# A change to a kernel

A Trainium2 kernel in raw Bass. Each change is traced through the code before it is run; then its result is given, and at the end why.

## The inputs

From the reference program:

~~~python
kernel_name = 'mk_decoder_postln_d1_seqx_r4_97d4a1'
~~~

The reference program's inputs, by name, type and shape:

~~~text
x: float32 [32, 128, 1024]
ctx_4096: float32 [32, 128, 1024]
L0_attn_wq: float32 [1024, 1024]
L0_attn_wk: float32 [256, 1024]
L0_attn_wv: float32 [256, 1024]
L0_attn_wo: float32 [1024, 1024]
L0_xattn_weight: float32 [128, 128, 3]
L0_ffn_A: float32 [8, 16, 1024]
L0_ffn_B: float32 [8, 1024, 16]
L0_ffn_Wr: float32 [8, 1024]
L0_ffn_br: float32 [8]
~~~

## The kernel

This version passes the check below. Parts that the changes do not touch are left out, as marked.

~~~python
from contextlib import ExitStack
import numpy as np
import concourse.bass as bass
from concourse import mybir
F32 = mybir.dt.float32
F32R = mybir.dt.float32r
ALU = mybir.AluOpType
ACT = mybir.ActivationFunctionType
AX = mybir.AxisListType
B, S, D = 32, 128, 1024
P = 128
KT = D // P
HEADS, KVH, DH = 32, 8, 32
NU = 2
# ... lines 15 to 18 left out
BANK = 512
KV = KVH * DH
NG = 3
SLOTS = NG * KT
# ... lines 23 to 26 left out
LN_EPS = 1e-5
COS_EPS = 1e-8
MASKED = 1e30
TAPS = 3
# ... lines 31 to 39 left out
def after(t, per, k):
    return t * per + k
# ... lines 42 to 47 left out
def valid(t):
    return not isinstance(t, int) or 0 <= t < B
def at_step(t, n):
    return isinstance(t, int) and t == n
def steps(eng, step, first, last, lead, tail):
    lo, hi = first + lead, last - tail + 1
    assert lo % 2 == 0 and hi % 2 == 0
    for t in range(first, lo):
        step(t, t % 2)
    with eng.Fori(lo // 2, hi // 2) as i:
        step(i * 2, 0)
        step(i * 2 + 1, 1)
    for t in range(hi, last + 1):
        step(t, t % 2)
def later_weights(weights):
    lo = weights[:, NG * KT * BANK:2 * NG * KT * BANK]
    both = weights[:].rearrange("p (l m) -> p l m", l=2)
    rest = KT * D + D
    return (both[:, :, 0:KT * D].rearrange("p l (t n) -> p l t n", t=KT),
            both[:, :, KT * D:rest],
            lo[:, rest:rest + 2 * TAPS * P].rearrange("p (l n) -> p l n", l=2))
def build(nc, xT, x, ctx_in, wqkv, wo, wx, wa, wb, br, rope, mask, ident, out):
# ... lines 70 to 72 left out
    with ExitStack() as both:
        weights = both.enter_context(nc.sbuf_tensor("weights", [P, 2 * NG * KT * BANK], F32R))
        raw = both.enter_context(nc.sbuf_tensor("raw", [P, 2, D], F32))
        halves = both.enter_context(nc.sbuf_tensor("halves", [P, 2, 2, KT, S], F32R))
        wo_ps = [both.enter_context(nc.psum_tensor(f"wo_ps{n}", [P, BANK], F32)) for n in range(2)]
        xn0 = both.enter_context(nc.sbuf_tensor("xn0", [P, D], F32))
        kept = both.enter_context(nc.sbuf_tensor("kept", [P, D // 4 + BANK], F32))
        att = both.enter_context(nc.sbuf_tensor("att", [P, TAPS, D], F32))
        handoff = (
            xn0, [both.enter_context(nc.semaphore(f"xn_in{n}")) for n in range(2)],
            [both.enter_context(nc.semaphore(f"o_in{n}")) for n in range(2)],
            both.enter_context(nc.semaphore("o_hi")),
            both.enter_context(nc.semaphore("o_lo")),
            both.enter_context(nc.semaphore("wo_done")),
            [both.enter_context(nc.semaphore(f"ot_out{n}")) for n in range(NU)],
            both.enter_context(nc.semaphore("ot_read")),
            both.enter_context(nc.semaphore("sim_made")),
            both.enter_context(nc.semaphore("sim_out")),
            both.enter_context(nc.semaphore("added0")),
            both.enter_context(nc.semaphore("counted0")),
            both.enter_context(nc.sbuf_tensor("y0", [P, D], F32)),
            both.enter_context(nc.sbuf_tensor("stats0", [P, 2, 6], F32)),
# ... lines 95 to 101 stand in the diff
        with ExitStack() as ctx:
            part2(nc, ctx, weights, raw, halves, wo_ps, handoff, x, wa, br, ident, ot_dram, sim_dram, out)
def part1(nc, ctx, weights, raw, halves, wo_ps, handoff, xT, ctx_in, wqkv, wo, wx, wb,
          rope, mask, ident, x, ot_dram, cs_dram, sim_dram):
    def sb(name, shape, dt=F32):
        return ctx.enter_context(nc.sbuf_tensor(name, shape, dt))
    def ps(name):
        return ctx.enter_context(nc.psum_tensor(name, [P, BANK], F32))
    def sem(name):
        return ctx.enter_context(nc.semaphore(name))
    w_sb = weights[:].rearrange("p (l g t n) -> p l g t n", l=2, g=NG, t=KT)
# ... lines 113 to 119 stand in the diff
    zero = sb("zero", [P, 1])
    rot1 = sb("rot1", [P, 2, BANK])
    rot2 = y0[:].rearrange("p (r n) -> p r n", r=2)
    qn = (xn0[:, BANK:D], xn0[:, 0:BANK])
    kx = [rot1[:, r, KV:BANK] for r in range(2)]
    v_new = sb("v_new", [P, 2, KV])
    v_t = sb("v_t", [P, 2, KV])
    qt = sb("qt", [P, NU, BANK])
    kt = sb("kt", [P, 2, KV])
    sm = sb("sm", [P, 2, BANK])
    smin = sb("smin", [P, 2, NI])
    pexp = sb("pexp", [P, 2, BANK])
    psum_row = sb("psum_row", [P, 2, NI])
    prec = sb("prec", [P, 2, NI])
    pn = sb("pn", [P, 2, BANK])
    blocks = sb("blocks", [P, NU, QB, NJ, NI, SB])
    pt = sb("pt", [P, NU, QB, NJ, NI, SB])
    ot = sb("ot", [P, NU, BANK])
    ctx_t = sb("ctx_t", [P, (CB + 1) * S])
    sq = xn1
# ... lines 140 to 149 left out
    set_up = sem("set_up")
# ... lines 151 to 154 left out
    qkv_done = sem("qkv_done")
# ... lines 156 to 194 left out
    PIECES = NG * GP
    HD = D // 2
    block = ctx.enter_context(nc.Block())
# ... lines 198 to 201 left out
    def w_piece(n, part):
        return w_sb[:, part, n // GP, (n % GP) * WK:(n % GP + 1) * WK, :]
# ... lines 204 to 206 left out
    landing = [raw[:, 1], ctx_t[:, 0:D], raw[:, 0]]
# ... lines 208 to 218 left out
        wait(eng, later_lo[by], sum((m in BY_POOL) == by for m in range(n + 1)))
    QD = D // 4
    HALF_QD = QD // 2
    right, ot_last = kept
    ot_first = xn0[:, BANK:D]
    def sim_parts(late):
        rows = slice(4 * FIRST, P) if late else slice(0, 4 * FIRST)
        flat = nb if late else att[:].rearrange("p k d -> p (k d)")
# ... lines 227 to 232 left out
    def _(sp):
# ... lines 234 to 242 left out
        def move_v(t, par):
            wait(sp, pv_done, after(t - 2, NU, NU))
            wait(sp, rope_read, after(t, NG, 1))
            sp.dma_start(v_t[:, par], v_new[:, par]).then_inc(v_in, 16)
        def move_p(a, u):
            if at_step(a, 0):
                sp.wait_ge(set_up, 3)
# ... lines 250 to 266 left out
        def load_later(n):
# ... lines 268 to 272 left out
            elif n == 2:
                wait(sp, o_lo, 2)
# ... lines 275 to 283 left out
        def load_o(t):
# ... lines 285 to 289 left out
            sp.dma_start(raw[:, t], ot_dram[t]).then_inc(o_in[t], 16)
        def load_third_o():
# ... lines 292 to 294 left out
            sp.dma_start(raw[:, 0], ot_dram[2]).then_inc(o_in[0], 16)
# ... lines 296 to 304 left out
        def store_zeros():
            sp.wait_ge(set_up, 1)
# ... lines 307 to 309 left out
        def store_sims(late):
# ... lines 311 to 316 left out
            sp.dma_start(sim_row(sim_dram, 2, 0, first, count), to_own).then_inc(own_out, 16)
# ... lines 318 to 329 left out
        def step(t, par):
# ... lines 331 to 386 left out
            if at_step(t, EARLY + 6):
                sp.wait_ge(own_out, 16)
                sp.wait_ge(sim_out, 16 * 6)
                start_att(sp, att, att_in[0], sim_dram, 0, 0, D)
            if at_step(t, B - 1):
                load_later(4)
                sp.dma_start(xn1[:], x[1]).then_inc(xn_in[1], 16)
# ... lines 394 to 396 left out
    def _(pe):
        def project(t, par, g, k):
            if g == 0 and k == 0:
                wait(pe, x_lo, after(t, 2, 2))
            if k == 0:
                wait(pe, rope_read, after(t, NG, g - 1))
# ... lines 403 to 407 left out
            if k == KT - 1:
                mm.then_inc(qkv_done, 1)
        def turn_k(t, par):
            wait(pe, roped, after(t, NG, 1))
# ... lines 412 to 415 left out
        def turn_q(t, u):
            wait(pe, roped, after(t, NG, 2 + u))
# ... lines 418 to 447 left out
        def project_out(t, n, k):
            if n == 0 and k == 0:
                wait(pe, o_lo, 2 * (t + 1))
            if t == 0 and n == 0:
                later_done(pe, k)
            if t == 0 and k == 0:
                wait(pe, rope_read, after(B - 1, NG, n + 2))
            if t == 1 and k == 0:
                wait(pe, added0, n + 1)
            for m, (ol, wl) in enumerate(((0, 0), (0, 1), (1, 0))):
                mm = pe.matmul(wo_ps[n][:], halves[:, t, ol, k], wo_sb[:, wl, k, n * BANK:(n + 1) * BANK],
                               start=(k == 0 and m == 0), stop=(k == KT - 1 and m == 2))
            if k == KT - 1:
                mm.then_inc(wo_done, 1)
        def step(t, par):
            a, b, c = t - 1, t - 2, t - 3
            if at_step(t, 0):
                pe.wait_ge(set_up, 2)
                for _ in range(WARM):
# ... lines 467 to 502 left out
    def _(dve):
        def rotate(t, par, g):
# ... lines 505 to 508 left out
            wait(dve, qkv_done, after(t, NG, g + 1))
            wait(dve, roped, after(t, NG, g - 1))
# ... lines 511 to 514 left out
            dve.tensor_tensor(o1, q3, cos, ALU.mult)
# ... lines 516 to 519 left out
            ins = dve.tensor_tensor(o2.rearrange("p h (z d) -> p h z d", z=2), swapped, sin, ALU.mult)
# ... lines 521 to 524 left out
        def mask_min(a, c):
# ... lines 526 to 529 left out
            for i in range(NI):
                ins = dve.tensor_tensor_reduce(sm[:, c % 2, i * P:(i + 1) * P], s_ps[i][:, j * P:(j + 1) * P],
                                               mask_t[:], 1.0, 3e38, ALU.add, ALU.min, smin[:, c % 2, i:i + 1])
# ... lines 533 to 543 left out
                          ).then_inc(turned, 1)
        def low_later(n):
            dve.wait_ge(later_hi, n + 1)
            for src, hi, lo in later_parts(n):
                ins = dve.tensor_tensor(lo, src, hi.bitcast(F32), ALU.subtract)
            ins.then_inc(later_lo[0], 1)
        def sum_neighbours(t):
            wait(dve, nb_done, after(t, 2, 2))
            wait(dve, cs_out, after(t, 16, 0))
            dve.tensor_reduce(csum[:, 1], nb[:].rearrange("p (j s) -> p j s", s=S), AX.X, ALU.add).then_inc(summed, 1)
        def neighbours_of_second():
            dve.wait_ge(c_in, 16 * 2)
            dve.wait_ge(summed, 1)
            dve.tensor_tensor(nb[:], ctx_t[:, 0:D], ctx_t[:, S:S + D], ALU.mult).then_inc(nb_done, 2)
        def add_first(half):
            cols = slice(half * BANK, (half + 1) * BANK)
            dve.wait_ge(wo_done, half + 1)
            dve.wait_ge(xn_in[0], 16)
            dve.wait_ge(roped, NG * B)
# ... lines 563 to 568 stand in the diff
            dve.tensor_scalar(norm, sums, COS_EPS * COS_EPS, None, ALU.max).then_inc(cs_bound, 1)
        def invert_norms(late, lo, hi):
            norm = sim_parts(late)[2][:, lo:hi]
            dve.wait_ge(root, late + 1)
            dve.reciprocal(norm, norm).then_inc(cos_step, 1)
        def pair_norms(late):
            norm, to_right, to_own = sim_parts(late)[2:5]
            dve.wait_ge(cos_step, 4 * late + 2)
            dve.tensor_tensor(to_right, norm[:, 0:QD], norm[:, 1:QD + 1], ALU.mult).then_inc(cos_step, 1)
            dve.tensor_tensor(to_own, norm[:, 0:QD], norm[:, 0:QD], ALU.mult).then_inc(cos_step, 1)
        def cosines(late):
            sums, mults, _, to_right, to_own = sim_parts(late)
            dve.wait_ge(cos_step, 4 * late + 3)
            dve.tensor_tensor(to_right, to_right, mults, ALU.mult).then_inc(sim_made, 1)
            dve.wait_ge(cos_step, 4 * late + 4)
            dve.tensor_tensor(to_own, to_own, sums[:, 0:QD], ALU.mult).then_inc(sim_made, 1)
        for n in range(PIECES):
            dve.wait_ge(w_hi, n + 1)
            dve.tensor_tensor(w_piece(n, 1), stage(n), w_piece(n, 0).bitcast(F32), ALU.subtract).then_inc(w_lo, 1)
# ... lines 588 to 592 left out
        def step(t, par):
            a, b = t - 1, t - 2
            if at_step(t, 0):
                dve.wait_ge(x_hi, 2)
                dve.tensor_tensor(xs[:, 1, 1], xraw[:, 1], xs[:, 1, 0].bitcast(F32), ALU.subtract).then_inc(x_lo, 2)
                return
            for p in range(NC):
# ... lines 600 to 619 left out
                if p > 0 and valid(a):
                    invert(a, p - 1)
                if at_step(t, 1) and p == 1:
                    sum_neighbours(0)
                if p == 3 and valid(t) and not at_step(t, 1) or at_step(t, 1) and p == 6:
                    sum_neighbours(t)
                if p < BEHIND and valid(b):
                    turn_p(b, NC - BEHIND + p)
                if p >= BEHIND and valid(a):
                    turn_p(a, p - BEHIND)
                if p == 2 and valid(t):
                    rotate(t, par, 0)
                if at_step(t, B - 1) and p in (4, 7):
                    low_later((p - 4) // 3 * 2)
                if at_step(t, B) and p == 3:
                    bound_sums(True)
                if at_step(t, B) and p in (2, 4, 5):
                    low_later(p + 2)
                if at_step(t, B) and p == 7:
# ... lines 639 to 648 stand in the diff
        def high_x(t, par):
            wait(act, x_in[par], arrivals(t, par))
            wait(act, qkv_done, after(t - 2, NG, NG))
            nc.scalar.copy(xs[:, par, 0], xraw[:, par]).then_inc(x_hi, 1)
        def square(t):
            wait(act, c_in, after(t, 16, 16))
            wait(act, cs_out, after(t, 16, 0))
            for j in range(CB):
                cols = slice(j * S, (j + 1) * S)
                ins = nc.scalar.activation(sq[:, cols], ctx_t[:, cols], ACT.Square, accum_out=csum[:, 0, j:j + 1])
            ins.then_inc(sq_done, 1)
        def copy_q(t, u):
            wait(act, q_turned, after(t, NU, u + 1))
            wait(act, scored, after(t - 1, NU, u + 1))
            nc.scalar.copy(qt[:, u], turn_ps[:]).then_inc(qt_in, 1)
        def copy_k(t, par):
            wait(act, k_turned, after(t, 1, 1))
            wait(act, scored, after(t - 2, NU, NU))
            nc.scalar.copy(kt[:, par], turn_ps[:, 0:KV]).then_inc(kt_in, 1)
# ... lines 668 to 676 left out
        def read_ot(a, u):
            wait(act, pv_done, after(a, NU, u + 1))
            if at_step(a, B - 1):
                if u == 0:
                    act.wait_ge(added0, 2)
                nc.scalar.copy((ot_first, ot_last)[u], pv_ps[:]).then_inc(ot_read, 1)
                return
            wait(act, ot_out[u], after(a, 16, 0))
            nc.scalar.copy(ot[:, u], pv_ps[:]).then_inc(ot_read, 1)
# ... lines 686 to 692 left out
        def high_later(n):
            act.wait_ge(qkv_done, after(B - 1, NG, min(n // (KT // 2), 2) + 1))
            parts = later_parts(n)
            arrived = [m for m in range(n + 1) if lands(m) == lands(n)]
            act.wait_ge(later_in[lands(n)], 16 * sum(len(later_parts(m)) for m in arrived))
            for src, hi, _ in parts:
                ins = nc.scalar.copy(hi, src)
            ins.then_inc(later_hi, 1)
        high_x(0, 0)
        for n in range(PIECES):
            act.wait_ge(w_in[n % STAGES], 16 * (n // STAGES + 1))
            nc.scalar.copy(w_piece(n, 0), stage(n)).then_inc(w_hi, 1)
        def load_fourth_o():
            act.wait_ge(o_lo, 4)
            for u in range(NU):
                act.wait_ge(ot_out[u], 16 * 4)
            act.dma_start(raw[:, 1], ot_dram[3]).then_inc(o_in[1], 16)
        def take_root(late):
            norm = sim_parts(late)[2]
# ... lines 712 to 720 stand in the diff
                copy_k(0, 0)
                high_x(1, 1)
                square(0)
                copy_q(0, 0)
                return
            if valid(t) and not at_step(t, 1):
                square(t)
            for p in range(NC):
                if p == 7 and at_step(t, LAST):
                    move_last_row()
                if p == 3 and valid(a):
                    copy_q(a, 1)
                if p == 2 and valid(t + 1):
                    high_x(t + 1, 1 - par)
                if p == 3 and valid(c) and not at_step(t, LAST):
                    read_ot(c, 1)
                if p == 5 and valid(b) and not at_step(t, LAST):
                    read_ot(b, 0)
                if p == 7 and at_step(t, LAST):
# ... lines 740 to 745 stand in the diff
                    read_ot(b, 1)
                if p == 6 and valid(t):
                    copy_k(t, par)
                if p == 7 and valid(t):
                    copy_q(t, 0)
                if valid(a):
                    exponent(a, p)
                if at_step(t, 1) and p == 3:
                    square(1)
                if at_step(t, B - 1):
                    if p == 2:
                        high_out(0)
                    if p in (3, 4):
                        high_later(p - 3)
                    if p in (5, 6):
                        high_later(p - 3)
                if at_step(t, B):
                    if p == 1:
# ... lines 764 to 766 left out
                    if p == 6:
                        high_out(1)
# ... lines 769 to 772 left out
    def _(pool):
        def low_x(t, par, half):
            k = slice(half * KT // 2, (half + 1) * KT // 2)
            wait(pool, x_hi, after(t, 1, 1))
            pool.tensor_tensor(xs[:, par, 1, k], xraw[:, par, k], xs[:, par, 0, k].bitcast(F32),
                               ALU.subtract).then_inc(x_lo, 1)
        def neighbour(t, half):
            lo, hi = half * HD, (half + 1) * HD
            wait(pool, c_in, after(t, 16, 16))
            wait(pool, summed, after(t - 1, 1, 1))
            pool.tensor_tensor(nb[:, lo:hi], ctx_t[:, lo:hi], ctx_t[:, lo + S:hi + S], ALU.mult).then_inc(nb_done, 1)
        def add_k(t, par):
            r = par % 2
            wait(pool, rope_read, after(t, NG, 1))
            wait(pool, k_turned, after(t - 1, 1, 1))
            pool.tensor_tensor(kx[par], rot1[:, r, 0:KV], rot2[:, r, 0:KV], ALU.add).then_inc(roped, 1)
        def add_q(t, par, u):
            r = (par + 1 + u) % 2
            wait(pool, rope_read, after(t, NG, 2 + u))
            wait(pool, q_turned, after(t - 1, NU, u + 1))
            pool.tensor_tensor(qn[u][:], rot1[:, r], rot2[:, r], ALU.add).then_inc(roped, 1)
        def scale(a, c):
            wait(pool, inverted, after(a, NC, c + 1))
            wait(pool, turned, after(a, NC, c - 1))
# ... lines 797 to 804 stand in the diff
            pool.wait_ge(later_hi, n + 1)
            for src, hi, lo in later_parts(n):
                ins = pool.tensor_tensor(lo, src, hi.bitcast(F32), ALU.subtract)
            ins.then_inc(later_lo[1], 1)
        def low_out(t, half):
            cols = slice(half * HD, (half + 1) * HD)
            pool.wait_ge(o_hi, t + 1)
            hi, lo = (halves[:, t, part].rearrange("p t s -> p (t s)")[:, cols] for part in range(2))
            pool.tensor_tensor(lo, raw[:, t, cols], hi.bitcast(F32), ALU.subtract).then_inc(o_lo, 1)
        def step(t, par):
            a, b = t - 1, t - 2
            if at_step(t, 0):
                add_k(0, 0)
                pool.wait_ge(w_lo, PIECES - STAGES + STAGES // 2)
                pool.memset(pt[:], 0.0).then_inc(set_up, 1)
                add_q(0, 0, 0)
                neighbour(0, 0)
                neighbour(0, 1)
                return
            for p in range(NC):
# ... lines 825 to 829 left out
                    add_q(a, 1 - par, 1)
                if p == 0 and valid(b):
                    scale(b, NC - 1)
                if p > 0 and valid(a):
                    scale(a, p - 1)
                if p in (2, 3) and valid(t + 1):
                    low_x(t + 1, 1 - par, p - 2)
                if at_step(t, 1) and p in (6, 7):
                    neighbour(2, p - 6)
                if p in (5, 7) and valid(t + 1) and not at_step(t, 1):
                    neighbour(t + 1, (p - 5) // 2)
                if at_step(t, B - 1):
                    if p in (3, 4):
                        low_out(0, p - 3)
                    if p in (6, 7):
                        low_later(1 + 2 * (p - 6))
                if at_step(t, B) and p in (3, 6):
                    low_later(p + 2)
                if at_step(t, B) and p == 7:
# ... lines 849 to 854 stand in the diff
    cols, width = slice(lo, hi), hi - lo
    for (first, last), row in zip(RUNS, (0, 2, 3)):
        sp.dma_start(att[first:last, :, cols],
                     sim_dram[t, row, cols].unsqueeze(0).unsqueeze(0).broadcast_to([last - first, TAPS, width])
                     ).then_inc(arrived, 16)
    rows = sim_dram[t, 0:TAPS, cols]
    both_edges = bass.AP(tensor=rows.tensor, offset=rows.offset, ap=[[2 * (D + SIM_PAD), 2]] + [list(d) for d in rows.ap])
    sp.dma_start(att[EDGES[0]:EDGES[1] + 1:EDGES[1] - EDGES[0], :, cols], both_edges).then_inc(arrived, 16)
def sim_row(sim_dram, n, shift, first, count):
    row = sim_dram[first, n, 0:1]
    return bass.AP(tensor=row.tensor, offset=row.offset + shift,
                   ap=[[len(SIM_TABLE) * (D + SIM_PAD), count], [D // 4, 4], [1, D // 4]])
def part2(nc, ctx, weights, raw, halves, wo_ps, handoff, x, wa, br, ident, ot_dram, sim_dram, out):
    def sb(name, shape, dt=F32):
        return ctx.enter_context(nc.sbuf_tensor(name, shape, dt))
    def ps(name):
        return ctx.enter_context(nc.psum_tensor(name, [P, BANK], F32))
    def sem(name):
        return ctx.enter_context(nc.semaphore(name))
    wo_sb, wb_sb, wx_sb = later_weights(weights)
    wx_sb = wx_sb.rearrange("p l (k o) -> p l k o", k=TAPS)
# ... lines 876 to 882 stand in the diff
    y3 = sb("y3", [P, D])
    x1 = sb("x1", [P, 2, D + 2])
    prod = sb("prod", [P, PB, BANK])
    prods = sb("prods", [P, PB, 2, BANK], F32R)
    late = sb("late", [P, 2, 2, D])
    xt = sb("xt", [P, KT, S])
    wa_t = sb("wa_t", [P, KT * LOWW])
    br_t = sb("br_t", [P, H])
    id_t = sb("id2_t", [P, P])
    part_t = oraw[:, 1, BANK:BANK + P]
    logit = sb("logit", [P, H])
    nmax = sb("nmax", [P, 1])
    gate = sb("gate", [P, H])
    gsum = sb("gsum", [P, 1])
# ... lines 897 to 906 stand in the diff
    ffn_ps = [ps("ffn_ps0"), ps("ffn_ps1")]
    consts_in = sem("consts2_in")
# ... lines 909 to 917 stand in the diff
    prod_lo = sem("prod_lo")
    last_lo = sem("last_lo")
    part_made = sem("part_made")
    first_normed = sem("first_normed")
    late_normed = sem("late_normed")
    xt_late = sem("xt_late")
    scaled_out = sem("scaled_out")
    summed_out = sem("summed_out")
    conv_done = sem("conv_done")
    x2_turned = sem("x2_turned")
    xt_in = sem("xt_in")
    low_done = sem("low_done")
    low_step = sem("low_step")
    gate_in = sem("gate_in")
    gate_done = sem("gate_done")
    gated_done = sem("gated_done")
    low_turned = sem("low_turned")
    lt_hi = sem("lt_hi")
# ... lines 936 to 942 stand in the diff
    LEAD, TAIL = 6, 5
    UNITS = 2 * TAPS
    SLOTS2 = 2 * KT
    CONV_AT = (13, 13, 13, 20, 20, 20)
    FIRST_CONV_AT = (15, 16, 17, 18, 19, 20)
    LOWCHAIN = 2
    WARM = 8
    def ffn_place(t):
        return wo_ps if at_step(t, B - 2) else conv_ps if at_step(t, B - 1) else ffn_ps
    def ffn_out(t):
        return ffn_ps if at_step(t, B - 2) else ffn_place(t)
    def third(t):
        return 0 if at_step(t, B - 2) else 1 if at_step(t, B - 1) else 2
    def third_added(t, half):
        return after(t - 2 if at_step(t, B - 1) else t, 2, half + 1)
    def third_y(t):
        return yz[1] if at_step(t, B - 1) else y3
    def conv_at(t):
# ... lines 961 to 963 left out
    def lt_home(t, part):
        return os_t[:, 1, 1, part] if at_step(t, B - 1) else lt[:, part]
# ... lines 966 to 970 left out
    def prods_home(t, m, part):
        if own_home(t, m):
            both = os_t[:, (m - PB) // 2, (m - PB) % 2].rearrange("p t s -> p (t s)")
            return both[:, part * BANK:(part + 1) * BANK]
        return prods[:, m % PB, part]
    block = ctx.enter_context(nc.Block())
    @block.sync
    def _(sp):
        def load_o(t, par):
            wait(sp, o_lo, after(t - 2, 2, 2))
            sp.dma_start(oraw[:, par], ot_dram[t]).then_inc(o_in[par], 16)
# ... lines 982 to 984 left out
        def load_att(t, h):
            wait(sp, prod_done, after(t - 1, UNITS, TAPS * (h + 1)))
            start_att(sp, att, att_in[h], sim_dram, t, h * BANK, (h + 1) * BANK)
        def step(t, par):
# ... lines 989 to 994 left out
            if at_step(t, 1):
                sp.wait_ge(own_out, 16 * 2)
# ... lines 997 to 1022 left out
    def _(pe):
        def project(t, par, n, k):
            if n == 0 and k == 0:
                wait(pe, o_lo, after(t, 2, 2))
# ... lines 1027 to 1031 left out
            if k == KT - 1:
                mm.then_inc(wo_done, 1)
# ... lines 1034 to 1112 left out
        expand(B - 3)
        pe.wait_ge(added[1], 2 * (B - 2) + 1)
        for _ in range(WARM):
            pe.matmul(conv_ps[0][:], wx_sb[:, 0, 0], wo_sb[:, 0, 0, 0:BANK], start=True, stop=True)
        convolve(B - 1, 0)
        turn_x2(B - 2, 0, 0)
        convolve(B - 1, 1)
        turn_x2(B - 2, 0, 1)
        for m in range(2, UNITS):
            convolve(B - 1, m)
        reduce_rank(B - 2)
        carry_x2(B - 2, 0, 0)
        carry_x2(B - 2, 0, 1)
        turn_low(B - 2)
        turn_x2(B - 1, 1, 0)
        turn_x2(B - 1, 1, 1)
        reduce_rank(B - 1)
        expand(B - 2)
        turn_low(B - 1)
# ... lines 1132 to 1140 stand in the diff
                wait(dve, wo_done, after(t, 2, half + 1))
                if half == 0:
                    wait(dve, xn_in[par], arrivals(t, par))
                dst = yz[0][:, cols]
                ins = dve.tensor_tensor(dst, wo_ps[half][:], xn[par][:, cols], ALU.add)
            elif n == 1:
                wait(dve, conv_done, after(t, UNITS, TAPS * (half + 1)))
                wait(dve, normed[1], after(t - 1, 1, 1))
                dst = yz[1][:, cols]
                ins = dve.tensor_tensor(dst, conv_ps[half][:], x1[:, par, 1 + half * BANK:1 + (half + 1) * BANK], ALU.add)
            else:
                wait(dve, ffn_done, after(t, 2, half + 1))
                if at_step(t, B - 1):
                    dve.wait_ge(normed[1], B)
                else:
                    wait(dve, normed[2], after(t - 1, 1, 1))
                dst = third_y(t)[:, cols]
                ins = dve.scalar_tensor_tensor(dst, ffn_place(t)[half][:], FFN_SCALE, x2[:, par, cols], ALU.mult, ALU.add)
            ins.then_inc(added[n], 1)
# ... lines 1160 to 1173 left out
        def average(t, n):
# ... lines 1175 to 1177 left out
            dve.bn_aggr(mv[own][:], stats[own][:]).then_inc(averaged[n], 1)
            dve.wait_ge(averaged[n], after(t, 1, 1))
            dve.tensor_scalar(nmean[own][:], mv[own][:, 0:1], -1.0, None, ALU.mult)
            dve.tensor_scalar(var[own][:], mv[own][:, 1:2], LN_EPS / FFN_SCALE ** 2 if n == 2 and at_step(t, B - 2) else LN_EPS,
                              None, ALU.add).then_inc(var_done[n], 1)
        def multiply(t, par, m):
            h, k = divmod(m, TAPS)
            if m == 0:
                wait(dve, att_in[0], after(t, 64, 64))
            elif k == 0:
                wait(dve, att_in[1], after(t, 64, 0))
            if own_home(t, m):
                wait(dve, o_lo, 2 * ((m - PB) // 2 + B - 1))
# ... lines 1191 to 1196 left out
            dve.tensor_tensor(prod_home(t, m), att[:, k, h * BANK:(h + 1) * BANK],
                              x1[:, par, h * BANK + k:h * BANK + k + BANK], ALU.mult).then_inc(prod_done, 1)
        def rest_last(m):
            dve.wait_ge(prod_hi, after(B - 1, UNITS, m + 1))
            dve.tensor_tensor(prods_home(B - 1, m, 1), prod_home(B - 1, m), prods_home(B - 1, m, 0).bitcast(F32),
                              ALU.subtract).then_inc(last_lo, 1)
        def make_part():
            dve.wait_ge(consts_in, 48)
            dve.tensor_scalar(part_t[:], id_t[:], 1.0 / FFN_SCALE, None, ALU.mult).then_inc(part_made, 1)
        def normalise3_late(t, par):
            cols = slice(BANK, D)
            dve.wait_ge(shifted[2], t + 1)
            dve.wait_ge(stored[par], arrivals(t, par) - 16)
            dve.tensor_scalar(res[:, par, cols], third_y(t)[:, cols], rstd[third(t)][:], shift[third(t)][:],
                              ALU.mult, ALU.add).then_inc(late_normed, 1)
        def route(t):
# ... lines 1213 to 1215 left out
            dve.tensor_tensor(logit[:], ffn_place(t)[0][:, HR:LOWW], br_t[:], ALU.add).then_inc(low_step, 1)
            dve.wait_ge(low_step, after(t, LOWCHAIN, 1))
            dve.tensor_reduce(nmax[:], logit[:], AX.X, ALU.max, negate=True).then_inc(gate_in, 1)
        def gate_low(t):
            wait(dve, gate_done, after(t, 1, 1))
            dve.reciprocal(grec[:], gsum[:]).then_inc(low_step, 1)
            dve.wait_ge(low_step, after(t, LOWCHAIN, 2))
            dve.scalar_tensor_tensor(gated[:].rearrange("p (h r) -> p h r", h=H),
                                     ffn_place(t)[0][:, 0:HR].rearrange("p (h r) -> p h r", h=H), grec[:],
                                     gate[:].unsqueeze(2).broadcast_to([P, H, R]),
                                     ALU.mult, ALU.mult).then_inc(gated_done, 1)
        def copy_x2(t, n):
            dve.wait_ge(x2_turned, 2 * t + n + 1)
            dve.wait_ge(low_done, t)
            dve.tensor_copy(xt[:, n * NJ:(n + 1) * NJ].rearrange("p t s -> p (t s)"), ffn_place(t)[n][:]
                            ).then_inc(xt_late, 1)
        def low_lt(t):
            wait(dve, lt_hi, after(t, 1, 1))
            dve.tensor_tensor(lt_home(t, 1), ffn_place(t)[1][:, 0:S], lt_home(t, 0).bitcast(F32), ALU.subtract).then_inc(lt_lo, 1)
        def step(t, par):
            c, f, z = t - 1, t - 2, t - 3
            if valid(c):
                if not at_step(c, 0):
                    add(c, 1 - par, 0, 1)
# ... lines 1240 to 1246 stand in the diff
                add(z, 1 - par, 2, 1)
            if valid(c):
                multiply(c, 1 - par, 0)
            if valid(f):
                add(f, par, 1, 1)
                count(f, 1, 1)
                average(f, 1)
            if valid(c):
                multiply(c, 1 - par, 1)
            if valid(z):
                count(z, 2, 0)
                count(z, 2, 1)
                average(z, 2)
            if valid(c):
                multiply(c, 1 - par, 2)
            if valid(t) and not at_step(t, 0):
                add(t, par, 0, 0)
                count(t, 0, 0)
            if valid(c):
                multiply(c, 1 - par, 3)
                multiply(c, 1 - par, 4)
                add(c, 1 - par, 1, 0)
# ... lines 1269 to 1276 left out
        add(B - 1, 1, 0, 1)
# ... lines 1278 to 1280 left out
        add(B - 2, 0, 1, 1)
# ... lines 1282 to 1291 left out
        add(B - 1, 1, 1, 0)
        count(B - 1, 1, 0)
        add(B - 1, 1, 1, 1)
# ... lines 1295 to 1309 left out
        for half in range(2):
            add(B - 1, 1, 2, half)
# ... lines 1312 to 1315 left out
    def _(act):
        def high_o(t, par):
            wait(act, o_in[par], arrivals(t, par))
            wait(act, wo_done, after(t - 2, 2, 2))
            nc.scalar.copy(os_t[:, par, 0].rearrange("p t s -> p (t s)"), oraw[:, par]).then_inc(o_hi, 1)
        def high_prod(t, m):
            wait(act, prod_done, after(t, UNITS, m + 1))
            if own_home(t, m):
                wait(act, wo_done, 2 * ((m - PB) // 2 + B - 1))
            else:
                wait(act, conv_done, after(t, UNITS, m - PB + 1))
            nc.scalar.copy(prods_home(t, m, 0), prod_home(t, m)).then_inc(prod_hi, 1)
        def halves_of(t):
            return ((0, BANK), (BANK, D)) if at_step(t, B - 1) else ((0, D),)
        def normalise1(t, par):
            wait(act, shifted[0], after(t, 1, 1))
            for lo, hi in halves_of(t):
                ins = nc.scalar.activation(x1[:, par, 1 + lo:1 + hi], yz[0][:, lo:hi], ACT.Identity, bias=shift[0][:],
                                           scale=rstd[0][:])
                if hi < D:
                    ins.then_inc(first_normed, 1)
            ins.then_inc(normed[0], 1)
        def normalise2(t, par):
            wait(act, shifted[1], after(t, 1, 1))
            for lo, hi in halves_of(t):
                ins = nc.scalar.activation(x2[:, par, lo:hi], yz[1][:, lo:hi], ACT.Identity, bias=shift[1][:],
                                           scale=rstd[1][:])
                if hi < D:
                    ins.then_inc(first_normed, 1)
            ins.then_inc(normed[1], 1)
        def copy_x2(t, n):
            wait(act, x2_turned, after(t, 2, n + 1))
            wait(act, low_done, after(t - 1, 1, 1))
            nc.scalar.copy(xt[:, n * NJ:(n + 1) * NJ].rearrange("p t s -> p (t s)"),
# ... lines 1350 to 1354 left out
        def high_lt(t):
            wait(act, low_turned, after(t, 1, 1))
            if at_step(t, B - 1):
                wait(act, wo_done, 2 * B)
            else:
                wait(act, ffn_done, after(t - 1, 2, 2))
            nc.scalar.copy(lt_home(t, 0), ffn_place(t)[1][:, 0:S]).then_inc(lt_hi, 1)
        def scale_out(t, half):
            cols = slice(half * BANK, (half + 1) * BANK)
            act.wait_ge(ffn_done, 2 * t + half + 1)
            act.wait_ge(normed[2], t)
            nc.scalar.mul(third_y(t)[:, cols], ffn_place(t)[half][:], FFN_SCALE).then_inc(scaled_out, 1)
        def normalise3(t, par):
            wait(act, shifted[2], after(t, 1, 1))
            wait(act, stored[par], arrivals(t, par) - 16)
            for half in range(2 if at_step(t, B - 2) else 1):
                cols = slice(half * BANK, (half + 1) * BANK if third(t) < 2 else D)
                src = ffn_out(t)[half][:] if at_step(t, B - 2) else third_y(t)[:, cols]
                ins = nc.scalar.activation(res[:, par, cols], src, ACT.Identity, bias=shift[third(t)][:],
                                           scale=rstd[third(t)][:])
            ins.then_inc(normed[2], 1)
        def step(t, par):
            c, f, z = t - 1, t - 2, t - 3
            early = not at_step(t, 0) and not at_step(t, 1)
            if valid(t + 1) and early:
# ... lines 1380 to 1387 stand in the diff
                high_prod(c, 1)
            if valid(f):
                normalise2(f, par)
            if valid(c):
                high_prod(c, 2)
            if valid(z):
                normalise3(z, 1 - par)
            if valid(f):
                copy_x2(f, 0)
            if valid(c):
                high_prod(c, 3)
            if valid(f):
                copy_x2(f, 1)
            if valid(c):
                high_prod(c, 4)
            if valid(f):
                gates(f)
            if valid(c):
                high_prod(c, 5)
# ... lines 1407 to 1430 left out
    def _(pool):
        def low_o(t, par, half):
            cols = slice(half * D // 2, (half + 1) * D // 2)
            wait(pool, o_hi, after(t, 1, 1))
            hi, lo = (os_t[:, par, part].rearrange("p t s -> p (t s)")[:, cols] for part in range(2))
            pool.tensor_tensor(lo, oraw[:, par, cols], hi.bitcast(F32), ALU.subtract).then_inc(o_lo, 1)
        def invert_root(t, n):
            own = third(t) if n == 2 else n
            wait(pool, var_done[n], after(t, 1, 1))
            if own == n:
                wait(pool, normed[n], after(t - 1, 1, 1))
            pool.tensor_tensor(rstd[own][:], var[own][:], power[:], ALU.pow).then_inc(rstd_done[n], 1)
            pool.wait_ge(rstd_done[n], after(t, 1, 1))
            pool.tensor_tensor(shift[own][:], nmean[own][:], rstd[own][:], ALU.mult).then_inc(shifted[n], 1)
        def low_prod(t, m):
            wait(pool, prod_hi, after(t, UNITS, m + 1))
            pool.tensor_tensor(prods[:, m % PB, 1], prod[:, m % PB], prods[:, m % PB, 0].bitcast(F32),
                               ALU.subtract).then_inc(prod_lo, 1)
        def add_out(t, par, half):
# ... lines 1450 to 1464 stand in the diff
                low_prod(c, 0)
            if valid(f):
                invert_root(f, 1)
            if valid(c):
                low_prod(c, 1)
            if valid(z):
                invert_root(z, 2)
            if valid(c):
                low_prod(c, 2)
            if valid(t + 1) and early:
                low_o(t + 1, 1 - par, 1)
            if valid(c):
                for m in range(3, UNITS):
                    low_prod(c, m)
        steps(pool, step, 0, B - 1, LEAD, TAIL - 3)
        invert_root(B - 1, 0)
        invert_root(B - 2, 1)
        add_out(B - 3, 1, 0)
# ... lines 1483 to 1495 left out
def kernel(**inputs):
# ... lines 1497 to 1501 left out
    cols = np.concatenate([f["L0_attn_wk"], f["L0_attn_wv"], q]).reshape(NG, BANK, KT, P)
# ... lines 1503 to 1526 left out
~~~

## The check

Each version is built for the chip and then run in the instruction-level simulator with its race detector on. The run must end, and the outputs must be finite and agree with the reference within bounds. A version can fail by a data race, a semaphore race, a deadlock, NaN or inf, wrong values, a read of memory that it has not written, or a refusal by the build. The simulator fills memory that was never written with NaN and refuses most reads of bytes that still belong to an earlier tile. The race detector takes semaphore waits and drains, with what follows from them, as order. Queue order serves between TensorE's matmuls and transposes, except in the row-tile case below; on another engine it does not order a compute instruction's write after an earlier compute instruction's read, whatever the distance. It also counts as data races, when nothing orders them, two engines on one PSUM bank and 32-partition quadrant, reads included; two matmuls from different row tiles of one tiling mode into one bank and quadrant; and two Pool instructions in which different Q7 cores both read or both write the same 16 partitions, the cores being counted from each operand's start partition. A wait on an engine's compute instruction covers its earlier compute instructions. Most reads of SBUF or PSUM bytes last written under another tensor's name are refused, padding included.

## Change 1, to the kernel above

~~~diff
--- before.py
+++ after.py
@@ -95,7 +95,11 @@
             both.enter_context(nc.sbuf_tensor("xn1", [P, D], F32)),
             (kept[:, 0:D // 4], kept[:, D // 4:]),
             att, [both.enter_context(nc.semaphore(f"att_in{n}")) for n in range(2)],
-            both.enter_context(nc.semaphore("own_out")))
+            both.enter_context(nc.semaphore("own_out")),
+            both.enter_context(nc.sbuf_tensor("mv0", [P, 2], F32)),
+            both.enter_context(nc.sbuf_tensor("moments", [P, 4, 3], F32)),
+            both.enter_context(nc.sbuf_tensor("power", [P, 1], F32)),
+            [both.enter_context(nc.semaphore(n)) for n in ("averaged0", "var_done0", "rstd_done0", "shifted0")])
         with ExitStack() as ctx:
             part1(nc, ctx, weights, raw, halves, wo_ps, handoff, xT, ctx_in, wqkv, wo, wx, wb,
                   rope, mask, ident, x, ot_dram, cs_dram, sim_dram)
@@ -113,7 +117,8 @@
     xraw = raw[:].rearrange("p a (t s) -> p a t s", t=KT)
     xs = halves
     (xn0, xn_in, o_in, o_hi, o_lo, wo_done, ot_out, ot_read, sim_made, sim_out,
-     added0, counted0, y0, stats0, xn1, kept, att, att_in, own_out) = handoff
+     added0, counted0, y0, stats0, xn1, kept, att, att_in, own_out,
+     mv0, moments, power, first_steps) = handoff
     rope_t = sb("rope_t", [P, 2, 2, 1, DH])
     mask_t = sb("mask_t", [P, S])
     id_t = sb("id_t", [P, P])
@@ -563,6 +568,17 @@
             dve.tensor_tensor(y0[:, cols], wo_ps[half][:], xn0[:, cols], ALU.add).then_inc(added0, 1)
             dve.wait_ge(added0, half + 1)
             dve.bn_stats(stats0[:, half], y0[:, cols]).then_inc(counted0, 1)
+        def low_third_out():
+            dve.wait_ge(o_hi, 3)
+            hi, lo = (halves[:, 0, part].rearrange("p t s -> p (t s)") for part in range(2))
+            dve.tensor_tensor(lo, raw[:, 0], hi.bitcast(F32), ALU.subtract).then_inc(o_lo, 2)
+        def average_first():
+            averaged0, var_done0 = first_steps[0:2]
+            dve.wait_ge(counted0, 2)
+            dve.bn_aggr(mv0[:], stats0[:]).then_inc(averaged0, 1)
+            dve.wait_ge(averaged0, 1)
+            dve.tensor_scalar(moments[:, 2, 0:1], mv0[:, 0:1], -1.0, None, ALU.mult)
+            dve.tensor_scalar(moments[:, 0, 0:1], mv0[:, 1:2], LN_EPS, None, ALU.add).then_inc(var_done0, 1)
         def bound_sums(late):
             sums, _, norm = sim_parts(late)[0:3]
             dve.wait_ge(cs_in, 32 * (late + 1))
@@ -639,10 +655,12 @@
                     add_first(0)
             if at_step(t, LAST):
                 add_first(1)
+                average_first()
                 invert_norms(True, 0, HALF_QD)
                 invert_norms(True, HALF_QD, QD + 1)
                 pair_norms(True)
                 cosines(True)
+                low_third_out()
         steps(dve, step, 0, LAST, LEAD, TAIL)
     @block.scalar
     def _(act):
@@ -712,9 +730,12 @@
             act.wait_ge(cs_bound, late + 1)
             nc.scalar.activation(norm, norm, ACT.Sqrt).then_inc(root, 1)
         def high_out(t):
-            act.wait_ge(o_in[t], 16)
-            act.wait_ge(qkv_done, after(B - 2 + t, NG, NG))
-            nc.scalar.copy(halves[:, t, 0].rearrange("p t s -> p (t s)"), raw[:, t]).then_inc(o_hi, 1)
+            act.wait_ge(o_in[t % 2], 16 * (t // 2 + 1))
+            if t < 2:
+                act.wait_ge(qkv_done, after(B - 2 + t, NG, NG))
+            else:
+                act.wait_ge(wo_done, 2 * (t - 1))
+            nc.scalar.copy(halves[:, t % 2, 0].rearrange("p t s -> p (t s)"), raw[:, t % 2]).then_inc(o_hi, 1)
         def step(t, par):
             a, b, c = t - 1, t - 2, t - 3
             if at_step(t, 0):
@@ -740,6 +761,7 @@
                     read_ot(b, 0)
                     high_later(9)
                     load_fourth_o()
+                    high_out(2)
                 if p == 5 and at_step(t, EARLY):
                     take_root(False)
                 if p == 7 and (at_step(t, B) or at_step(t, LAST)):
@@ -797,8 +819,15 @@
             pool.tensor_tensor(pn[:, c % 2].rearrange("p (i s) -> p i s", i=NI),
                                pexp[:, c % 2].rearrange("p (i s) -> p i s", i=NI),
                                prec[:, c % 2].unsqueeze(2).broadcast_to([P, NI, S]), ALU.mult).then_inc(scaled, 1)
+        def invert_root_first():
+            _, var_done0, rstd_done0, shifted0 = first_steps
+            pool.wait_ge(var_done0, 1)
+            pool.tensor_tensor(moments[:, 1, 0:1], moments[:, 0, 0:1], power[:], ALU.pow).then_inc(rstd_done0, 1)
+            pool.wait_ge(rstd_done0, 1)
+            pool.tensor_tensor(moments[:, 3, 0:1], moments[:, 2, 0:1], moments[:, 1, 0:1], ALU.mult).then_inc(shifted0, 1)
         pool.memset(zero[:], 0.0).then_inc(set_up, 1)
         pool.memset(sm[:, 0], 0.0).then_inc(set_up, 1)
+        pool.memset(power[:], -0.5)
         low_x(0, 0, 0)
         low_x(0, 0, 1)
         def low_later(n):
@@ -849,6 +878,7 @@
                     low_out(1, 0)
             if at_step(t, LAST):
                 low_out(1, 1)
+                invert_root_first()
                 low_later(9)
         steps(pool, step, 0, LAST, LEAD, TAIL)
 def start_att(sp, att, arrived, sim_dram, t, lo, hi):
@@ -876,7 +906,8 @@
     PB = 3
     oraw, os_t = raw, halves
     (xn0, xn_in, o_in, o_hi, o_lo, wo_done, ot_out, ot_read, sim_made, sim_out,
-     added0, counted0, y0, stats0, xn1, kept, att, att_in, own_out) = handoff
+     added0, counted0, y0, stats0, xn1, kept, att, att_in, own_out,
+     mv0, moments, power, first_steps) = handoff
     right, ot_last = kept
     xn = (xn0, xn1)
     yz = (y0, sb("y1", [P, D]))
@@ -897,10 +928,8 @@
     grec = sb("grec", [P, 1])
     gated = sb("gated", [P, HR])
     lt = sb("lt", [P, 2, S], F32R)
-    power = sb("power", [P, 1])
     stats = [stats0] + [sb(f"stats{n}", [P, 2, 6]) for n in range(1, 3)]
-    mv = [sb(f"mv{n}", [P, 2]) for n in range(3)]
-    moments = sb("moments", [P, 4, 3])
+    mv = [mv0] + [sb(f"mv{n}", [P, 2]) for n in range(1, 3)]
     var, rstd, nmean, shift = ([moments[:, m, n:n + 1] for n in range(3)] for m in range(4))
     x2, res = late[:, 0], late[:, 1]
     conv_ps = [ps("conv_ps0"), ps("conv_ps1")]
@@ -909,9 +938,9 @@
     set_up = sem("set_up2")
     added = [added0] + [sem(f"added{n}") for n in range(1, 3)]
     counted = [counted0] + [sem(f"counted{n}") for n in range(1, 3)]
-    averaged = [sem(f"averaged{n}") for n in range(3)]
-    var_done = [sem(f"var_done{n}") for n in range(3)]
-    rstd_done = [sem(f"rstd_done{n}") for n in range(3)]
+    averaged = [first_steps[0]] + [sem(f"averaged{n}") for n in range(1, 3)]
+    var_done = [first_steps[1]] + [sem(f"var_done{n}") for n in range(1, 3)]
+    rstd_done = [first_steps[2]] + [sem(f"rstd_done{n}") for n in range(1, 3)]
     normed = [sem(f"normed{n}") for n in range(3)]
     prod_done = sem("prod_done")
     prod_hi = sem("prod_hi")
@@ -936,7 +965,7 @@
     lt_lo = sem("lt_lo")
     ffn_done = sem("ffn_done")
     held = sem("held2")
-    shifted = [sem(f"shifted{n}") for n in range(3)]
+    shifted = [first_steps[3]] + [sem(f"shifted{n}") for n in range(1, 3)]
     stored = [sem("stored0"), sem("stored1")]
     last_stored = sem("last_stored")
     LAST = B + 2
@@ -1132,9 +1161,9 @@
         expand(B - 1)
     @block.vector
     def _(dve):
-        dve.memset(power[:], -0.5).then_inc(set_up, 1)
         dve.memset(x1[:, :, 0:1], 0.0).then_inc(set_up, 1)
         dve.memset(x1[:, :, D + 1:D + 2], 0.0).then_inc(set_up, 1)
+        dve.wait_ge(set_up, 2)
         def add(t, par, n, half):
             cols = slice(half * BANK, (half + 1) * BANK)
             if n == 0:
@@ -1240,7 +1269,7 @@
                     count(c, 0, 1)
             if valid(z):
                 low_lt(z)
-            if valid(c):
+            if valid(c) and not at_step(c, 0):
                 average(c, 0)
             if valid(z):
                 add(z, 1 - par, 2, 0)
@@ -1380,8 +1409,6 @@
                 high_o(t + 1, 1 - par)
             if valid(z):
                 high_lt(z)
-            if at_step(t, 1):
-                high_o(2, 0)
             if valid(c):
                 normalise1(c, 1 - par)
                 high_prod(c, 0)
@@ -1450,15 +1477,11 @@
             cols = slice(half * BANK, (half + 1) * BANK)
             pool.wait_ge(scaled_out, 2 * (t - B + 3) + half + 1)
             pool.tensor_tensor(third_y(t)[:, cols], third_y(t)[:, cols], x2[:, par, cols], ALU.add).then_inc(summed_out, 1)
-        pool.wait_ge(set_up, 3)
         def step(t, par):
             c, f, z = t - 1, t - 2, t - 3
             early = not at_step(t, 0) and not at_step(t, 1)
-            if valid(c):
+            if valid(c) and not at_step(c, 0):
                 invert_root(c, 0)
-            if at_step(t, 1):
-                low_o(2, 0, 0)
-                low_o(2, 0, 1)
             if valid(t + 1) and early:
                 low_o(t + 1, 1 - par, 0)
             if valid(c):
~~~

### Trace

1. The hunks in order.
 - Handoff: `mv0` [P,2], `moments` [P,4,3], `power` [P,1] and four semaphores now outlive `part1`.
 - `part1` unpacks them.
 - DVE gains `low_third_out` (halves[:,0,1], raw[:,0], o_lo +2) and `average_first` (stats0, mv0, moments columns 2 and 0).
 - Both are called at LAST.
 - ACT `high_out` is generalised to t=2 and called at LAST, p=7.
 - Pool gains `invert_root_first` and an unsignalled `power` memset. The call sits between low_out(1,1) and low_later(9).
 - `part2` unpacks the handed objects, and its own power, mv0, moments and four semaphores of index 0 go.
 - DVE in `part2` loses the power memset and gains `wait_ge(set_up, 2)`.
 - average(0,0), high_o(2,0), both low_o(2,0,·), invert_root(0,0) and Pool's `wait_ge(set_up, 3)` go.

2. Is load three in place when `high_out(2)` reads raw[:,0]? It waits `o_in[0] >= 16 * (2 // 2 + 1)` = 32. Load zero gives 16, and `load_third_o` gives the next 16 into raw[:,0]. `load_third_o`'s own waits are left out and unchanged. For t=0 and 1 the formula gives o_in[0]>=16 and o_in[1]>=16, as before. The read is covered by the full DMA count.

3. Overwriting halves[:,0,0] needs project_out(0) finished. `wo_done >= 2*(2-1)` = 2 counts n=0 and n=1 of t=0. The first increment of t=1 comes after `wait(pe, added0, n + 1)` and after those in PE order, and matmuls complete in program order. DVE writes halves[:,0,1] only after o_hi>=3, which ACT raises after the same wo_done wait, so that write inherits the order.

4. Can o_lo be met by the wrong increments? Pool gives 1 to 4 from low_out(0) and low_out(1); DVE then gives +2. PE's project_out(1) waits 4, as does `load_fourth_o`. ACT passes o_lo>=4 in `load_fourth_o` before it issues `high_out(2)`, and DVE waits o_hi 3. The +2 therefore cannot substitute for Pool's fourth increment. The total is 6 at the end of `part1`. In `part2`, project(2) waits 2*2+2=6 and load_o(4,0) waits after(2,2,2)=6. The removed low_o(2) halves contributed the same 2, so high_o(3)/low_o(3) still meet o_hi 4 and give 7 and 8.

5. Could the LAST step lock up? ACT at p=7 runs move_last_row(), read_ot(b,0), high_later(9), load_fourth_o, high_out(2), then read_ot(b,1).
 - read_ot(b,0) for sample B-1 already waits added0 2, hence wo_done 2, so the second wait of high_out(2) adds nothing.
 - load_fourth_o's o_lo 4 needs Pool low_out(1,1), which precedes invert_root_first.
 - Pool's new wait on var_done0 needs DVE average_first, after add_first(1), after wo_done 2.
 - project_out(0) needs the wo pieces by k = 0..7 through later_done. Pool's pieces 1, 3, 5 and 8 all come before LAST, and piece 9 is not among k=0..7.
 - DVE low_third_out stands after cosines(True), so it holds back no sim row.
 Even if `load_third_o` waited on piece 9, high_later(9) precedes high_out(2), and Pool reaches low_later(9) through var_done0 alone, which closes no cycle.

6. One residue remains: the SP position of load_third_o against a wait on read_ot(B-1,1), or against a late `take_root(True)`. Those lines are left out. What prints is that ot_read and ot_last are handed to `part2`, and that the ACT gap beside high_out(1) lies in the t=B branch, before LAST. No cycle is visible.

7. The statistics in `part1`. bn_aggr waits `counted0, 2` and raises averaged0. DVE waits on it before reading mv0, which the Trainium skill's vector page requires, since DRAIN alone leaves a same-engine read stale. The two tensor_scalars write moments column 2, then column 0; the increment on the second covers the first. Pool waits var_done0 1, writes column 1 by pow, waits rstd_done0 1, then writes column 3 with shifted0 +1. All operands are [P,1] in SBUF and the ALU ops are those of the former invert_root.

8. Who orders the `power` memset before the pow? It has no increment. Later Pool instructions do: low_x raises x_lo, and low_out raises o_lo. PE waits o_lo before project_out(0), DVE waits wo_done in add_first, and Pool waits var_done0. That chain returns to Pool and covers the memset. `part1` set_up counts are unchanged: 2 from the head and 1 from the pt memset, for waits of 1, 2 and 3. The value -0.5 is kept under the same tensor in `part2`.

9. The `part2` counts. normalise1(0) waits shifted[0] 1, already given. average(1,0) waits averaged[0] after(1,1,1)=2: 1 carried, 1 new. var_done, rstd_done and shifted go to 2 in the same way. invert_root(1,0) waits normed[0] 1, which follows normalise1(0)'s reads of shift and rstd. For t=0 the skipped pair is exactly what `part1` did, and `not at_step(c, 0)` is true for register c.

10. The removed `pool.wait_ge(set_up, 3)`: it guarded power and, by transitivity, the x1 edge memsets read by DVE multiply. Two increments remain and `dve.wait_ge(set_up, 2)` orders the edges directly. Printed code holds no other wait of 3 on set_up2. ACT's x1 writes start at column 1 and stop at D, clear of columns 0 and D+1.

11. y0 under normalise1(0) and then add(1,·,0,0): the add follows multiply(0), which reads x1. Its wait lies in left-out lines and is untouched. stats0 was read by bn_aggr, whose completion DVE waited for in `part1`.

12. Space: `part1` gains 60 payload bytes per partition, 8+48+4, and `part2` swaps equals. The exact `part1` total cannot be formed because several sizes are left out. Four semaphores more in `part1` are four fewer in `part2`.

13. Forecast: no fault shows in the printed lines. The riskiest new access is the DVE/ACT overwrite of halves[:,0], closed by `act.wait_ge(wo_done, 2 * (t - 1))` and `dve.wait_ge(o_hi, 3)`. Next is the unsignalled power memset, closed through o_lo, wo_done and var_done0. The remaining doubt is SP's hidden order at LAST, where a stall would be a deadlock. A pass is expected.

Verdict before the run: it passes the check (chance of passing: 85 in 100).

### Result

The version passed the check. It also gave the right result on a Trainium2 chip.

## Why change 1 passed

A near version failed with a data race:

~~~text
RaceCondition: Single-core race (core 0)
READ(x1) without proper synchronization with prior op WRITE(x1) which is DVE instruction #2857, but this READ is only synchronized with DVE instructions through #2856.
Prior Instruction I-8219 : DVE Memset out=[dt.float32@x1_set:[[2052, 128], [1026, 2]]] mode=Const constant=0  update:S[set_up2]++1
Current Instruction I-8223 : DVE TensorTensor wait:S[normed0]>=1 out=[dt.float32@prod_set:[[1536, 128], [1, 512]]] in=[dt.float32@att_set:[[3072, 128], [1, 512]], dt.float32@x1_set:[[2052, 128], [1, 512]]] op=AluOpType.mult  update:S[prod_done]++1
~~~

From that version to this one (the hunks that bear on the fault; 6 others are left out):

~~~diff
--- before.py
+++ after.py
@@ -1155,4 +1164,5 @@
         dve.memset(x1[:, :, 0:1], 0.0).then_inc(set_up, 1)
         dve.memset(x1[:, :, D + 1:D + 2], 0.0).then_inc(set_up, 1)
+        dve.wait_ge(set_up, 2)
         def add(t, par, n, half):
             cols = slice(half * BANK, (half + 1) * BANK)
@@ -1470,5 +1478,4 @@
             pool.wait_ge(scaled_out, 2 * (t - B + 3) + half + 1)
             pool.tensor_tensor(third_y(t)[:, cols], third_y(t)[:, cols], x2[:, par, cols], ALU.add).then_inc(summed_out, 1)
-        pool.wait_ge(set_up, 2)
         def step(t, par):
             c, f, z = t - 1, t - 2, t - 3
~~~

The easiest place to break is the zero border of `x1`. DVE writes it with `dve.memset(x1[:, :, 0:1], 0.0)` and its twin, and `multiply` reads it on the same engine. The Trainium skill's vector page says that DRAIN does not make a same-engine read after write safe, and the check counts only semaphore waits and drains.

Before the change one route ran round, beside DVE's own wait on `averaged[0]` in `average(0, 0)`, which already covered the earlier memsets. Pool waited for `set_up` 3, `invert_root` raised `shifted[0]`, `normalise1` raised `normed[0]`, and DVE waited on that. Now sample 0's `shifted[0]` comes from `part1`, so `normed0>=1` says nothing about the memsets. `dve.wait_ge(set_up, 2)` orders both directly.

The near version had `pool.wait_ge(set_up, 2)` instead. Its message names the DVE Memset that updates `set_up2`, and a TensorTensor that waits only for `S[normed0]>=1` and is synchronised only through #2856, one short of memset #2857. The Pool wait no longer reached DVE before that read. The read's 512 columns make column 0 the likely border.

The new overwrite of `halves[:, 0]` is held by `act.wait_ge(wo_done, 2 * (t - 1))`, then `dve.wait_ge(o_hi, 3)`.

The trace in hindsight. The forecast was right. Step 10 decided it: it saw that the removed Pool wait had covered the `x1` edge memsets by transitivity, and that `dve.wait_ge(set_up, 2)` replaces it. It did not spell out that skipping `average(0, 0)` and `invert_root(0, 0)` cuts both routes whatever Pool waits for; the near run shows that. The recount agrees: `o_in[0]` 32, `wo_done` 2, `o_lo` 4 then 6, `averaged[0]` 2, and 60 bytes. Steps 2, 6 and 11 rested partly on left-out lines. The pass settles step 6's doubt about SP's order at the last step, and the message shows the `normed0>=1` wait of the multiply that step 11 relied on.

To carry over. When a first iteration's work moves to an earlier phase, list which set-up writes were ordered only through its semaphore chain, including an engine's own memsets that it later reads. Check that each now has a wait that reaches the reader.
